# Counting sort by destination: histogram restored on the branch for unsorted edges, and per-engine entries added to the histogram block

A Trainium2 kernel in raw Bass, reviewed for correctness before it was run.

## The reference

~~~python
import numpy as np
import jax
import jax.numpy as jnp
def _softmax(x, axis=-1):
    return jax.nn.softmax(x, axis=axis)
def _gelu(x):
    return jax.nn.gelu(x, approximate=True)
def _silu(x):
    return jax.nn.silu(x)
def _sigmoid(x):
    return jax.nn.sigmoid(x)
def _layernorm(x, axis=-1, eps=1e-05):
    m = jnp.mean(x, axis=axis, keepdims=True)
    v = jnp.var(x, axis=axis, keepdims=True)
    return (x - m) / jnp.sqrt(v + eps)
def _scatter_add(tgt, idx, src, axis=0):
    return tgt.at[idx].add(src)
def _segment_sum(src, seg, n):
    return jax.ops.segment_sum(src, seg, n)
kernel_name = 'mk_gnn_resnorm_d2_gnn_r8_799a5f'
def setup_inputs(seed: int=0):
    np.random.seed(seed)
    _w = jnp.asarray
    def _rec_inputs():
        import jax
        import jax.numpy as jnp
        _gk = jax.random.key(seed)
        x = -0.0007083 + 1.001 * jax.random.normal(jax.random.fold_in(_gk, 1), (6250, 48), jnp.float32)
        src = jax.random.randint(jax.random.fold_in(_gk, 2), (200000,), 0, 6250, jnp.int32)
        dst = jnp.minimum((6250 * jax.random.uniform(jax.random.fold_in(_gk, 3), (200000,)) ** 2.0).astype(jnp.int32), 49999)
        _o = jnp.argsort(dst, stable=True)
        src = src[_o]
        dst = dst[_o]
        edge_attr_40 = jax.random.uniform(jax.random.fold_in(_gk, 12), (200000, 40), jnp.float32, 0.0, 1)
        edge_weight = jax.random.uniform(jax.random.fold_in(_gk, 14), (200000,), jnp.float32, 0.0, 7.99999)
        node_type_119 = jax.random.randint(jax.random.fold_in(_gk, 15), (6250,), 0, 119, jnp.int32)
        node_vec = jax.random.uniform(jax.random.fold_in(_gk, 16), (6250,), jnp.float32, 0.0, 3.99996)
        return (x, src, dst, edge_attr_40, edge_weight, node_type_119, node_vec)
    x, src, dst, edge_attr_40, edge_weight, node_type_119, node_vec = _rec_inputs()
    def _L0_gnn_setup():
        import jax, jax.numpy as jnp
        import numpy as np
        N = 6250
        E = 150000
        H = 48
        RBF = 40
        L = 4
        NELEM = 119
        G = 32
        CUT = 6.0
        def _ln(x, g, b):
            m = x.mean(-1, keepdims=True)
            v = ((x - m) ** 2).mean(-1, keepdims=True)
            return (x - m) * jax.lax.rsqrt(v + 1e-05) * g + b
        key = jax.random.key(seed)
        k = jax.random.split(key, 16)
        s = 0.1
        return {'h': jax.random.normal(k[0], (N, H), jnp.float32), 'edge_index': jax.random.randint(k[1], (2, E), 0, N), 'edge_attr': jax.random.uniform(k[2], (E, RBF), dtype=jnp.float32), 'distances': jax.random.uniform(k[3], (E,), dtype=jnp.float32) * 8.0, 'atom_z': jax.random.randint(k[4], (N,), 0, NELEM), 'node_mult': jax.random.uniform(k[5], (N,), dtype=jnp.float32) * 3.0 + 1.0, 'batch': jnp.sort(jax.random.randint(k[6], (N,), 0, 64)), 'Wq': jax.random.normal(k[7], (L, H, H), jnp.float32) * s, 'gq': jnp.ones((L, H), jnp.float32), 'bq': jnp.zeros((L, H), jnp.float32), 'Wk': jax.random.normal(k[8], (L, H, H), jnp.float32) * s, 'gk': jnp.ones((L, H), jnp.float32), 'bk': jnp.zeros((L, H), jnp.float32), 'Wm': jax.random.normal(k[9], (L, H, H), jnp.float32) * s, 'Wu': jax.random.normal(k[10], (L, 2 * H, H), jnp.float32) * s, 'go': jnp.ones((L, H), jnp.float32), 'bo': jnp.zeros((L, H), jnp.float32), 'F1W': jax.random.normal(k[11], (RBF, H), jnp.float32) * s, 'F1b': jnp.zeros((H,), jnp.float32), 'F2W': jax.random.normal(k[12], (H, H), jnp.float32) * s, 'F2b': jnp.zeros((H,), jnp.float32), 'gn': jnp.ones((H,), jnp.float32), 'bn': jnp.zeros((H,), jnp.float32), 'emb': jax.random.normal(k[13], (NELEM, G), jnp.float32) * 0.01, 'adapt': jax.random.normal(k[14], (G, G), jnp.float32) * 0.01}
    _L0_gnn_all = _L0_gnn_setup()
    _L0_gnn_in = {k: v for k, v in _L0_gnn_all.items() if k in ('Wq', 'gq', 'bq', 'Wk', 'gk', 'bk', 'Wm', 'Wu', 'go', 'bo', 'F1W', 'F1b', 'F2W', 'F2b', 'gn', 'bn', 'emb', 'adapt')}
    del _L0_gnn_all
    def _L1_gnn_setup():
        import jax, jax.numpy as jnp
        import numpy as np
        key = jax.random.key(seed)
        k1, k2 = jax.random.split(key)
        N, C, E = (12500, 48, 200000)
        label_mat = jax.random.uniform(k1, (N, C), dtype=jnp.float32)
        edge_index = jax.random.randint(k2, (2, E), 0, N, dtype=jnp.int64)
        return {'label_mat': label_mat, 'edge_index': edge_index, 'num_nodes': N}
    _L1_gnn_all = _L1_gnn_setup()
    _L1_gnn_in = {k: v for k, v in _L1_gnn_all.items() if k in ()}
    del _L1_gnn_all
    return {'x': x, 'src': src, 'dst': dst, 'edge_attr_40': edge_attr_40, 'edge_weight': edge_weight, 'node_type_119': node_type_119, 'node_vec': node_vec, 'L0_gnn_Wq': _L0_gnn_in['Wq'], 'L0_gnn_gq': _L0_gnn_in['gq'], 'L0_gnn_bq': _L0_gnn_in['bq'], 'L0_gnn_Wk': _L0_gnn_in['Wk'], 'L0_gnn_gk': _L0_gnn_in['gk'], 'L0_gnn_bk': _L0_gnn_in['bk'], 'L0_gnn_Wm': _L0_gnn_in['Wm'], 'L0_gnn_Wu': _L0_gnn_in['Wu'], 'L0_gnn_go': _L0_gnn_in['go'], 'L0_gnn_bo': _L0_gnn_in['bo'], 'L0_gnn_F1W': _L0_gnn_in['F1W'], 'L0_gnn_F1b': _L0_gnn_in['F1b'], 'L0_gnn_F2W': _L0_gnn_in['F2W'], 'L0_gnn_F2b': _L0_gnn_in['F2b'], 'L0_gnn_gn': _L0_gnn_in['gn'], 'L0_gnn_bn': _L0_gnn_in['bn'], 'L0_gnn_emb': _L0_gnn_in['emb'], 'L0_gnn_adapt': _L0_gnn_in['adapt']}
def reference(x, src, dst, edge_attr_40, edge_weight, node_type_119, node_vec, L0_gnn_Wq, L0_gnn_gq, L0_gnn_bq, L0_gnn_Wk, L0_gnn_gk, L0_gnn_bk, L0_gnn_Wm, L0_gnn_Wu, L0_gnn_go, L0_gnn_bo, L0_gnn_F1W, L0_gnn_F1b, L0_gnn_F2W, L0_gnn_F2b, L0_gnn_gn, L0_gnn_bn, L0_gnn_emb, L0_gnn_adapt):
    import jax
    import jax.numpy as jnp
    def _L0_gnn_ref(h, edge_index, edge_attr, distances, atom_z, node_mult, batch, Wq, gq, bq, Wk, gk, bk, Wm, Wu, go, bo, F1W, F1b, F2W, F2b, gn, bn, emb, adapt):
        import jax, jax.numpy as jnp
        import numpy as np
        N = 6250
        E = 150000
        H = 48
        RBF = 40
        L = 4
        NELEM = 119
        G = 32
        CUT = 6.0
        def _ln(x, g, b):
            m = x.mean(-1, keepdims=True)
            v = ((x - m) ** 2).mean(-1, keepdims=True)
            return (x - m) * jax.lax.rsqrt(v + 1e-05) * g + b
        src, dst = (edge_index[0], edge_index[1])
        gate = jax.nn.silu(edge_attr @ F1W + F1b) @ F2W + F2b
        ei = emb[atom_z[src]]
        ej = emb[atom_z[dst]]
        gate = gate + (ei * (ej @ adapt)).sum(-1, keepdims=True)
        cw = jnp.where(distances < CUT, 0.5 * (jnp.cos(jnp.pi * distances / CUT) + 1.0), 0.0)
        mj = node_mult[dst]
        msg = gate * h[dst] * (cw * mj)[:, None]
        agg = jax.ops.segment_sum(msg, src, num_segments=N)
        tot = jnp.clip(jax.ops.segment_sum(mj, src, num_segments=N), 1e-08, None)
        h = _ln(h + agg / tot[:, None], gn, bn)
        logm = jnp.log(jnp.clip(node_mult, 1.0, None))
        for i in range(L):
            Q = _ln(h @ Wq[i], gq[i], bq[i])
            K = _ln(h @ Wk[i], gk[i], bk[i])
            qi = Q[src]
            kj = K[dst]
            score = (qi * kj).sum(-1) + 0.1 * (edge_attr * qi[:, :RBF]).sum(-1) + logm[dst]
            smax = jax.ops.segment_max(score, src, num_segments=N)
            es = jnp.exp(jnp.minimum(score - smax[src], 20.0))
            denom = jax.ops.segment_sum(es, src, num_segments=N)
            alpha = es / (denom[src] + 1e-10)
            m = h[dst] @ Wm[i]
            aggi = jax.ops.segment_sum(alpha[:, None] * m, src, num_segments=N)
            z = jnp.concatenate([h, aggi], axis=-1) @ Wu[i]
            z = jnp.where(z > 0, z, 0.01 * z)
            h = _ln(h + z, go[i], bo[i])
        return h
    def _L1_gnn_ref(label_mat, edge_index, num_nodes):
        import jax, jax.numpy as jnp
        import numpy as np
        row, col = (edge_index[0], edge_index[1])
        self_loop = jnp.arange(num_nodes, dtype=row.dtype)
        row = jnp.concatenate([row, self_loop])
        col = jnp.concatenate([col, self_loop])
        ones = jnp.ones_like(row, dtype=label_mat.dtype)
        deg = jax.ops.segment_sum(ones, row, num_segments=num_nodes)
        deg_inv_sqrt = jnp.where(deg > 0, jax.lax.rsqrt(deg), 0.0)
        norm = deg_inv_sqrt[row] * deg_inv_sqrt[col]
        msgs = label_mat[row] * norm[:, None]
        out = jax.ops.segment_sum(msgs, col, num_segments=num_nodes)
        return out
    edge_index = jnp.stack([src, dst])
    batch0 = jnp.zeros((6250,), jnp.int32)
    x = _layernorm(x + _L0_gnn_ref(x, edge_index, edge_attr_40, edge_weight, node_type_119, node_vec, batch0, L0_gnn_Wq, L0_gnn_gq, L0_gnn_bq, L0_gnn_Wk, L0_gnn_gk, L0_gnn_bk, L0_gnn_Wm, L0_gnn_Wu, L0_gnn_go, L0_gnn_bo, L0_gnn_F1W, L0_gnn_F1b, L0_gnn_F2W, L0_gnn_F2b, L0_gnn_gn, L0_gnn_bn, L0_gnn_emb, L0_gnn_adapt), axis=-1)
    x = _layernorm(x + _L1_gnn_ref(x, edge_index, 6250), axis=-1)
    return x
_drawn_inputs = setup_inputs
def setup_inputs(seed=0):
    import zlib
    import numpy as np
    out = dict(_drawn_inputs(seed))
    spreads = {'L0_gnn_gq': (1.0, 0.2),
     'L0_gnn_bq': (0.0, 0.1),
     'L0_gnn_gk': (1.0, 0.2),
     'L0_gnn_bk': (0.0, 2.0),
     'L0_gnn_go': (1.0, 0.2),
     'L0_gnn_bo': (0.0, 0.1),
     'L0_gnn_F1b': (0.0, 2.0),
     'L0_gnn_F2b': (0.0, 0.468),
     'L0_gnn_gn': (1.0, 0.2),
     'L0_gnn_bn': (0.0, 0.1)}
    factors = {'L0_gnn_emb': 64.0, 'L0_gnn_adapt': 64.0}
    for name, (base, spread) in spreads.items():
        noise = np.random.default_rng([zlib.crc32(name.encode()), seed]).standard_normal(out[name].shape)
        drawn = base * np.exp(spread * noise) if base else spread * noise
        out[name] = jnp.asarray(drawn.astype(out[name].dtype))
    for name, factor in factors.items():
        out[name] = (out[name] * factor).astype(out[name].dtype)
    return out
~~~

## The kernel before

This version passed the check below.

Parts that the change does not touch are left out, as marked.

~~~python
from contextlib import ExitStack
import concourse.bass as bass
from concourse import mybir
F32 = mybir.dt.float32
I32 = mybir.dt.int32
BF16 = mybir.dt.bfloat16
ALU = mybir.AluOpType
ACT = mybir.ActivationFunctionType
AX = mybir.AxisListType.X
P = 128
N = 6250
E = 200000
H = 48
RBF = 40
L = 4
GF = 32
NELEM = 119
NB = (N + P) // P
NN = NB * P
T = 1568
S = P * T
TC = 28
PAIRS = T // TC // 2
ROW = 44
C_CW, C_DST, C_SRC = 40, 41, 42
ST = 50
ZROW = S + P
RT = 8
RPAIRS = T // RT // 2
RQ = 4
RLOOPS = T // RT // RQ
HC = 112
OFF = 64
BIG = 1e30
CUT = 6.0
PI = 3.14159265358979
# ... lines 37 to 50 left out
def build(nc, a):
    root = ExitStack()
    with root:
        def sb(name, shape, dt=F32, ctx=root):
            return ctx.enter_context(nc.sbuf_tensor(name, shape, dt))
        def sem(name, ctx=root):
            return ctx.enter_context(nc.semaphore(name))
        def cleared(sems):
            with nc.Block() as block:
                @block.gpsimd
                def _(pool):
                    for s in sems:
                        nc.gpsimd.sem_clear(s)
        def two(name, ctx=root):
            return [sem(f"{name}{h}", ctx) for h in range(2)]
        bank = [root.enter_context(nc.psum_tensor(f"bank{i}", [P, 512], F32)) for i in range(8)]
        edges = nc.dram_tensor("edges_by_src", (S, ROW), F32, kind="Internal").ap()
        bydst = nc.dram_tensor("edges_by_dst", (S, 2), I32, kind="Internal").ap()
        fill = nc.dram_tensor("fill_rows", (S + NN, H), F32, kind="Internal").ap()
        state = nc.dram_tensor("state_rows", (S + P + 1, ST), F32, kind="Internal").ap()
        nodes = nc.dram_tensor("node_rows", (NN, 2 * H), F32, kind="Internal").ap()
        elems = nc.dram_tensor("element_rows", (NELEM, 2 * GF), F32, kind="Internal").ap()
# ... lines 73 to 87 left out
        with ExitStack() as ctx:
# ... lines 89 to 91 left out
            @block.gpsimd
            def _(pool):
                nc.gpsimd.iota(iota_i[:, :], [[1, P]], base=0, channel_multiplier=0).then_inc(iota_done, 1)
                nc.gpsimd.iota(pidx_i[:, :], [[0, 1]], base=0, channel_multiplier=1).then_inc(iota_done, 1)
# ... lines 96 to 107 left out
        def sort(key):
            tag = "sd"[key]
            keys_in = a["dst_cols" if key else "src_cols"]
            other_in = a["src_cols" if key else "dst_cols"]
            with ExitStack() as sems_ctx, ExitStack() as clear_ctx, ExitStack() as ctx:
                def s_(name, shape, dt=F32):
# ... lines 114 to 138 left out
                pos = [s_(f"pos_{q}", [P, RT], I32) for q in range(RQ)]
                rows = [s_(f"rows_{q}", [P, RT, ROW if key == 0 else 2], F32 if key == 0 else I32)
                        for q in range(RQ)]
                tot = s_("tot", [P, NB])
# ... lines 143 to 149 left out
                clear_ctx.callback(cleared, used)
                loaded, prep, chain = m_("loaded"), m_("prep"), m_("chain")
                hist_in, hist_out = mm_("hist_in"), m_("hist_out")
                hot, hist, prefix = mm_("hot"), mm_("tile_counts"), m_("prefix")
# ... lines 154 to 172 left out
                        lo1[h][:, :, :], iota_b[:, :].unsqueeze(1).broadcast_to([P, RT, P]),
                        lo_b[:, bass.ds(c0, RT)].unsqueeze(2).broadcast_to([P, RT, P]), ALU.is_equal)
                    nc.vector.tensor_tensor(
                        hi1[h][:, :, :], iota_b[:, 0:NB].unsqueeze(1).broadcast_to([P, RT, NB]),
                        hi_b[:, bass.ds(c0, RT)].unsqueeze(2).broadcast_to([P, RT, NB]), ALU.is_equal
                    ).then_inc(hist_in[h], 1)
                def check_order():
                    with nc.Block() as block:
                        @block.sync
                        def _(sp):
                            sp.dma_start(key_i[:, :], keys_in[:, :]).then_inc(loaded, 16)
                            sp.dma_start(oth_i[:, :], other_in[:, :]).then_inc(loaded, 16)
                            line = keys_in.rearrange("p t -> (p t)")
                            last_row = (P - 1) * T
                            sp.wait_ge(next_free, 1)
                            sp.dma_start(part_i[0:P - 1, :],
                                         line[1:1 + last_row].rearrange("(p t) -> p t", t=T)).then_inc(next_in, 16)
                            sp.dma_start(part_i[P - 1:P, 0:T - 1],
                                         line[1 + last_row:S].rearrange("(p t) -> p t", p=1)).then_inc(next_in, 16)
                            sp.wait_ge(paired, 1)
                            sp.dma_start(bydst.rearrange("(p t) f -> p t f", p=P), pairs[:, :, :]
                                         ).then_inc(pairs_out, 16)
                            sp.wait_ge(pairs_out, 16)
                        @block.scalar
                        def _(act):
                            act.wait_ge(loaded, 32)
                            nc.scalar.copy(pairs[:, :, 0], oth_i[:, :])
                            nc.scalar.copy(pairs[:, :, 1], key_i[:, :]).then_inc(paired, 1)
                        @block.tensor
                        def _(pe):
                            pe.wait_ge(falls_in, 1)
                            nc.tensor.matmul(tile_counts[0][:, 0:1], ones[:, :], falls[:, :], start=True, stop=True
                                             ).then_inc(falls_in, 1)
                        @block.vector
                        def _(dve):
                            c = Chain(dve, order_chain)
                            nc.vector.memset(part_i[:, :], NN).then_inc(next_free, 1)
                            dve.wait_ge(loaded, 32)
                            dve.wait_ge(next_in, 32)
                            c.link(nc.vector.tensor_tensor(w_all[:, :], part_i[:, :], key_i[:, :], ALU.is_lt))
                            nc.vector.tensor_reduce(falls[:, :], w_all[:, :], AX, ALU.add).then_inc(falls_in, 1)
                            dve.wait_ge(falls_in, 2)
                            c.link(nc.vector.tensor_copy(unsorted_i[:, :], tile_counts[0][:, 0:1]))
                def histogram():
                    with nc.Block() as block:
                        histogram_block(block)
                def histogram_block(block):
                    if key == 0:
                        @block.sync
                        def _(sp):
                            sp.dma_start(key_i[:, :], keys_in[:, :]).then_inc(loaded, 16)
                            sp.dma_start(oth_i[:, :], other_in[:, :]).then_inc(loaded, 16)
                            sp.dma_start(w_tmp[:, :], a["edge_weight"][:, :]).then_inc(loaded, 16)
                            fill_v = fill[0:S, :].rearrange("(p t) f -> p (t f)", p=P)
                            with sp.Fori(0, T // TC) as i:
                                sp.dma_start(fill_v[:, bass.ds(i * (TC * H), TC * H)], zeros[:, :]
                                             ).then_inc(zero_dma, 16)
                            sp.dma_start(state[S:S + P, :], zeros[:, 0:ST]).then_inc(zero_dma, 16)
                            sp.dma_start(state[ZROW:ZROW + 1, :], zeros[0:1, 0:ST]).then_inc(zero_dma, 16)
                            sp.wait_ge(zero_dma, 16 * (T // TC + 2))
                        @block.scalar
                        def _(act):
                            act.wait_ge(wchain, 9)
                            nc.scalar.activation(w_all[:, :], w_all[:, :], ACT.Sin, bias=half_pi[:, 0:1],
                                                 scale=-PI / CUT).then_inc(sine, 1)
                    @block.tensor
                    def _(pe):
                        pe.wait_ge(prep, 1)
                        nc.tensor.matmul(hist_ps[:, 0:NB], lo1[0][:, 0, :], hi1[0][:, 0, :], start=True, stop=False,
                                         skip_group_check=True).then_inc(hist_out, 1)
                        with pe.Fori(0, RPAIRS) as i:
                            for h in range(2):
                                pe.wait_ge(hist_in[h], i + 1)
                                for j in range(RT):
                                    ins = nc.tensor.matmul(hist_ps[:, 0:NB], lo1[h][:, j, :], hi1[h][:, j, :],
                                                           start=False, stop=False, skip_group_check=True)
                                ins.then_inc(hot[h], 1)
                        pe.wait_ge(prep, 2)
                        nc.tensor.matmul(hist_ps[:, 0:NB], lo1[0][:, 0, :], hi1[0][:, 0, :], start=False, stop=True,
                                         skip_group_check=True).then_inc(hist_out, 1)
                        pe.wait_ge(prep, 3)
                        nc.tensor.matmul(tot_ps[:, 0:NB], ones[:, :], count[key][:, :], start=True, stop=True)
                        nc.tensor.matmul(tot_ps[:, 64:64 + NB], after[:, :], count[key][:, :], start=True,
                                         stop=True).then_inc(prefix, 1)
                    @block.vector
                    def _(dve):
                        c = Chain(dve, chain)
                        w = Chain(dve, wchain)
                        c.link(nc.vector.memset(half_pi[:, :], PI / 2))
                        c.link(nc.vector.memset(lo_b[:, T:T + RT], 0.0))
                        c.link(nc.vector.memset(hi_b[:, T:T + RT], 0.0))
                        c.link(nc.vector.memset(lo1[0][:, 0, :], 0.0))
                        nc.vector.memset(hi1[0][:, 0, :], 0.0).then_inc(prep, 1)
                        dve.wait_ge(prep, 1)
                        if key == 0:
                            dve.wait_ge(loaded, 48)
                            w.link(nc.vector.tensor_single_scalar(w_all[:, :], w_tmp[:, :], 0.5 / CUT, ALU.mult))
                            w.link(nc.vector.tensor_copy(part_i[:, :], w_all[:, :]))
                            w.link(nc.vector.tensor_copy(w_all[:, :], part_i[:, :]))
                            w.link(nc.vector.scalar_tensor_tensor(w_all[:, :], w_all[:, :], -2 * CUT, w_tmp[:, :],
                                                                  ALU.mult, ALU.add))
                            w.link(nc.vector.scalar_tensor_tensor(w_all[:, :], w_all[:, :], -1.0, w_all[:, :],
                                                                  ALU.mult, ALU.max))
                            w.link(nc.vector.tensor_scalar(key_f[:, :], w_all[:, :], -1.0, 2 * CUT, ALU.mult, ALU.add))
                            w.link(nc.vector.tensor_tensor(w_all[:, :], w_all[:, :], key_f[:, :], ALU.min))
                            w.link(nc.vector.tensor_scalar(w_tmp[:, :], w_tmp[:, :], CUT, None, ALU.is_lt))
                            w.link(nc.vector.tensor_scalar(w_all[:, :], w_all[:, :], 0.0, None, ALU.max))
                        c.link(nc.vector.tensor_copy(key_f[:, :], key_i[:, :]))
                        c.link(nc.vector.tensor_single_scalar(part_i[:, :], key_i[:, :], P - 1, ALU.bitwise_and))
                        c.link(nc.vector.tensor_copy(lo_b[:, 0:T], part_i[:, :]))
                        c.link(nc.vector.tensor_single_scalar(part_i[:, :], key_i[:, :], 7, ALU.logical_shift_right))
                        c.link(nc.vector.tensor_copy(hi_b[:, 0:T], part_i[:, :]))
                        dve.wait_ge(hist_out, 1)
                        for h in range(2):
                            nc.vector.sem_inc(hot[h], 1)
                        with dve.Fori(0, RPAIRS) as i:
                            for h in range(2):
                                dve.wait_ge(hot[h], i + 1)
                                one_hot(h, (2 * i + h) * RT)
                        if key == 0:
                            dve.wait_ge(sine, 1)
                            w.link(nc.vector.tensor_scalar(w_all[:, :], w_all[:, :], 0.5, 0.5, ALU.mult, ALU.add))
                            w.link(nc.vector.tensor_tensor(w_all[:, :], w_all[:, :], w_tmp[:, :], ALU.mult))
                        for h in range(2):
                            dve.wait_ge(hot[h], RPAIRS + 1)
                        c.link(nc.vector.memset(lo1[0][:, 0, :], 0.0))
# ... lines 299 to 325 left out
                def rank_block(block):
                    @block.sync
                    def _(sp):
                        krow = a["dst_rows" if key else "src_rows"]
                        def load(i, q):
                            k = RQ * i + q
# ... lines 332 to 337 left out
                        for q in range(RQ):
                            nc.sync.sem_inc(rows_free[q], 1)
                            if q >= 2:
                                sp.wait_ge(keys_used[q % 2], q // 2)
                            load(0, q)
                        with sp.Fori(1, RLOOPS) as i:
                            for q in range(RQ):
                                sp.wait_ge(sent[q], 16 * RT * i)
                                nc.sync.sem_inc(rows_free[q], 1)
                                sp.wait_ge(keys_used[q % 2], (RQ // 2) * i + q // 2)
                                load(i, q)
# ... lines 349 to 351 left out
                    def _(act):
                        with act.Fori(0, RLOOPS) as i:
                            for q in range(RQ):
# ... lines 355 to 359 left out
                                if key == 0:
# ... lines 361 to 364 left out
                                    nc.scalar.copy(rows[q][:, :, C_SRC].bitcast(I32),
                                                   key_i[:, bass.ds(c0, RT)]).then_inc(payload[q], 1)
                                else:
                                    nc.scalar.copy(rows[q][:, :, 0], oth_i[:, bass.ds(c0, RT)])
                                    nc.scalar.copy(rows[q][:, :, 1], key_i[:, bass.ds(c0, RT)]
                                                   ).then_inc(payload[q], 1)
                    @block.gpsimd
                    def _(pool):
                        out = edges if key == 0 else bydst
                        with pool.Fori(0, RLOOPS) as i:
                            for q in range(RQ):
                                pool.wait_ge(pos_ok[q], i + 1)
                                pool.wait_ge(payload[q], i + 1)
                                nc.gpsimd.sem_inc(go, 1)
                                for j in range(RT):
# ... lines 380 to 388 left out
                                pe.wait_ge(hist_in[h], RPAIRS + n)
                                for j in range(RT):
                                    nc.tensor.transpose(bank_bf(turn_ps[h])[:, j * P:(j + 1) * P], lo1[h][:, j, :],
                                                        ident_b[:, :])
                                nc.tensor.matmul(tile_counts[h][:, 0:NB], lo1[h][:, 0, :], hi1[h][:, 0, :],
                                                 start=True, stop=True).then_inc(turned[h], 1)
                                for j in range(1, RT):
                                    ins = nc.tensor.matmul(tile_counts[h][:, j * NB:(j + 1) * NB], lo1[h][:, j, :],
                                                           hi1[h][:, j, :], start=True, stop=True)
                                ins.then_inc(hist[h], 1)
                                pe.wait_ge(turned_sb[h], n)
                                pe.wait_ge(seen_ok[h], n)
                                for j in range(RT):
                                    ins = nc.tensor.matmul(got_ps[h][:, j * NB:(j + 1) * NB],
                                                           lo1T[h][:, j * P:(j + 1) * P], seen[:, j, :],
                                                           start=True, stop=True)
                                ins.then_inc(got[h], 1)
                    @block.vector
                    def _(dve):
                        one_hot(0, 0)
                        per = RQ * (1 + 2 * (RT - 1) + 3)
                        with dve.Fori(0, RLOOPS) as i:
                            c = Chain(dve, rank_chain, per * i)
                            for q in range(RQ):
                                h, n = q % 2, (RQ // 2) * i + q // 2 + 1
                                k = RQ * i + q
                                dve.wait_ge(hist[h], n)
                                dve.wait_ge(key_dma[h], 16 * n)
                                c.link(nc.vector.tensor_copy(seen[:, 0, :], seen[:, RT, :]))
                                for j in range(RT):
                                    add = nc.vector.tensor_tensor(seen[:, j + 1, :], seen[:, j, :],
                                                                  tile_counts[h][:, j * NB:(j + 1) * NB], ALU.add)
                                    add.then_inc(seen_ok[h] if j == RT - 1 else rank_chain, 1)
                                    nc.vector.scalar_tensor_tensor(
                                        junk[:, :], keyrow[h][:, j * P:(j + 1) * P],
                                        key_f[:, bass.ds(k * RT + j, 1)],
                                        before[:, :], ALU.is_equal, ALU.mult, accum_out=within[:, j:j + 1]
                                    ).then_inc(keys_used[h] if j == RT - 1 else rank_chain, 1)
                                    if j == RT - 1:
                                        dve.wait_ge(seen_ok[h], n)
                                        dve.wait_ge(keys_used[h], n)
                                    else:
                                        c.k += 2
                                        dve.wait_ge(rank_chain, c.base + c.k)
                                one_hot(1 - h, (k + 1) * RT)
                                dve.wait_ge(got[h], n)
                                c.link(nc.vector.tensor_tensor(
                                    prod[:, :, :], got_ps[h][:, 0:RT * NB].rearrange("p (j n) -> p j n", j=RT),
                                    hi1[h][:, :, :], ALU.mult))
                                c.link(nc.vector.tensor_reduce(base[:, :], prod[:, :, :], AX, ALU.add))
                                c.link(nc.vector.tensor_tensor(base[:, :], base[:, :], within[:, :], ALU.add))
                                dve.wait_ge(rows_free[q], i + 1)
                                nc.vector.tensor_copy(pos[q][:, :], base[:, :]).then_inc(pos_ok[q], 1)
                            c.last(per)
                if key == 0:
                    histogram()
                    rank()
                else:
                    check_order()
                    with nc.If(nc.values_load(unsorted_i[0:1, 0:1], min_val=0, max_val=S) > 0):
                        rank()
        def bank_bf(b):
            return b[:, :].bitcast(BF16)
        try:
            sort(0)
        except BaseException as e:
            raise e.__context__ or e
        try:
            sort(1)
        except BaseException as e:
            raise e.__context__ or e
        passes(nc, a, root, sb, sem, two, bank, (edges, bydst, fill, state, nodes, elems),
               (iota_f, iota_b, pidx, ident, ones, after, count, first_i, last_i))
NGRP = (NB + 3) // 4
GATE_BANK = 10
def pass_sems(two, sem):
    names = ("row_landed", "fill_landed", "so_stored", "rows_used", "g_used", "qi_ready",
             "prod_done", "s_ready", "coef_ready", "v_done", "so_ready", "flags_ready", "cf_ready")
    d = {n: two(n) for n in names}
    for kind in ("init", "layer", "nbr"):
        d["g_landed", kind] = two(f"g_landed_{kind}")
        d["chain", kind] = sem(f"pass_chain_{kind}")
    return d
def passes(nc, a, root, sb, sem, two, bank, tabs, cst):
    edges, bydst, fill, state, nodes, elems = tabs
    iota_f, iota_b, pidx, ident, ones, after, count, first_i, last_i = cst
    qnodes = nc.dram_tensor("source_rows", (NN, H), F32, kind="Internal").ap()
    NCH = T // TC
    srcf = sb("srcf", [P, T])
    same = sb("same", [P, T])
    logm = sb("logm", [P, T])
    hc = sb("hc", [P, NB, HC])
    GW = 2 * TC * 2 * H
    arena = sb("arena", [P, 2 * GW])
    g_all = arena[:, 0:GW].rearrange("p (a t f) -> p a t f", a=2, t=TC)
    pf_all = arena[:, GW:2 * GW].rearrange("p (a f) -> p a f", a=4)
    x2 = arena[:, 0:GW]
    sq_all = arena[:, GW:2 * GW]
    ns = sb("ns", [P, NB, ST])
    ea = [sb(f"ea{h}", [P, TC, ROW]) for h in range(2)]
    pair_i = [sb(f"pair_i{h}", [P, TC, 2], I32) for h in range(2)]
    qi = [sb(f"qi{h}", [P, H, TC + 1]) for h in range(2)]
    cf = [sb(f"cf{h}", [P, H + 1, TC + 1]) for h in range(2)]
    ce = [sb(f"ce{h}", [P, H + 1, TC + 1]) for h in range(2)]
    v = [sb(f"v{h}", [P, H + 1, TC + 1]) for h in range(2)]
    so = [sb(f"so{h}", [P, TC, ST]) for h in range(2)]
    sc = [sb(f"sc{h}", [P, TC]) for h in range(2)]
    mx = [sb(f"mx{h}", [P, TC + 1]) for h in range(2)]
    k1 = [sb(f"k1{h}", [P, TC + 1]) for h in range(2)]
    d1 = [sb(f"d1{h}", [P, TC]) for h in range(2)]
    d2 = [sb(f"d2{h}", [P, TC]) for h in range(2)]
    es = [sb(f"es{h}", [P, TC]) for h in range(2)]
    pen = sb("pen", [P, TC])
    qc = sb("qc", [P, H])
    vc = sb("vc", [P, H + 1])
    mc = sb("mc", [P, 1])
    kc = sb("kc", [P, 1])
    first_key = sb("first_key", [P, 1], I32)
    prevf = sb("prevf", [P, 1])
    lastf = sb("lastf", [P, 1])
    cont = sb("cont", [P, 1])
# ... lines 510 to 537 left out
    PS = pass_sems(two, sem)
# ... lines 539 to 547 left out
    HALF = TC // 2
# ... lines 549 to 559 left out
    with ExitStack() as ctx:
# ... lines 561 to 567 left out
        block = ctx.enter_context(nc.Block())
        @block.sync
        def _(sp):
            sp.dma_start(emb[0:NELEM, :], a["emb"]).then_inc(sem_rows, 16)
# ... lines 572 to 597 left out
        @block.gpsimd
        def _(pool):
            pool.wait_ge(ee_dma, 16)
            for j in range(NB):
                nc.gpsimd.indirect_dma_start(out=eg[:, j, :], out_offset=None, in_=elems,
# ... lines 603 to 636 left out
    def publish(tag, run, src_rows, parts, sems):
# ... lines 638 to 641 left out
        with ExitStack() as ctx:
            block = ctx.enter_context(nc.Block())
            @block.sync
            def _(sp):
                for cols, values in parts:
# ... lines 647 to 650 left out
            @block.gpsimd
            def _(pool):
                for j in range(NB):
                    nc.gpsimd.indirect_dma_start(
                        out=fill, out_offset=bass.IndirectOffsetOnAxis(ap=first_i[:, j:j + 1], axis=0),
                        in_=src_rows[:, j, :], in_offset=None).then_inc(scattered, 16)
                pool.wait_ge(table, 16 * n_dma * run + 16 * n_dma)
                nc.gpsimd.sem_inc(go, 1)
                nc.gpsimd.indirect_dma_start(
# ... lines 660 to 664 left out
    def edge_pass(kind, run):
        m = PS
        done = {"init": 0, "layer": run + 1, "nbr": L + 1}[kind]
        keyed_done = {"init": 0, "layer": 0, "nbr": 1}[kind]
        rows_v = (bydst if kind == "nbr" else edges).rearrange("(p t) f -> p t f", p=P)
        fill_v = fill[0:S, :].rearrange("(p t) f -> p (t f)", p=P)
        state_v = state[0:S, :].rearrange("(p t) f -> p t f", p=P)
        keyed = kind in ("init", "nbr")
        rbuf = pair_i if kind == "nbr" else ea
        with ExitStack() as ctx:
            block = ctx.enter_context(nc.Block())
            @block.sync
            def _(sp):
                with sp.Fori(0, PAIRS) as i:
# ... lines 679 to 688 left out
            @block.gpsimd
            def _(pool):
                with pool.Fori(0, PAIRS) as i:
                    for h in range(2):
                        n = done * PAIRS + i + 1
                        pool.wait_ge(m["row_landed"][h], 16 * n)
                        pool.wait_ge(m["g_used"][h], n)
                        nc.gpsimd.sem_inc(go, 1)
                        for t in range(TC):
                            if kind == "nbr":
                                idx, src, out = pair_i[h][:, t, 0:1], qnodes, g_all[:, h, t, 0:H]
                            else:
                                idx = ea[h][:, t, C_DST:C_DST + 1].bitcast(I32)
                                src, out = nodes, g_all[:, h, t, :]
# ... lines 703 to 707 left out
            def _(act):
                with act.Fori(0, PAIRS) as i:
                    for h in range(2):
# ... lines 711 to 737 left out
                        act.wait_ge(m["v_done"][h], n)
                        w = H if kind == "nbr" else H + 1
                        if kind == "layer":
                            nc.scalar.copy(so[h][:, :, H + 1], mx[h][:, 1:TC + 1])
# ... lines 742 to 792 left out
            def _(dve):
# ... lines 794 to 799 left out
                with dve.Fori(0, PAIRS) as i:
                    c = Chain(dve, m["chain", kind], (run * PAIRS + i) * per)
                    for h in range(2):
# ... lines 803 to 807 left out
                        if keyed:
                            keys = pair_i[h][:, :, 1] if kind == "nbr" else ea[h][:, :, C_SRC + 1]
                            nc.vector.tensor_copy(srcf[:, bass.ds(k * TC, TC)], keys)
                            nc.vector.tensor_copy(k1[h][:, 0:1], kc[:, :])
# ... lines 812 to 857 left out
                        elif kind == "init":
# ... lines 859 to 893 left out
                            coef = cf
                        else:
                            dve.wait_ge(m["g_landed", kind][h], 16 * TC * (run * PAIRS + i + 1))
                            dve.wait_ge(m["so_ready"][h], n)
# ... lines 898 to 903 left out
                            coef = cf
                        w = H if kind == "nbr" else H + 1
                        c.link(nc.vector.tensor_copy(v[h][:, 0:w, 0], vc[:, 0:w]))
                        dve.wait_ge(m["g_used"][h], n + 1)
# ... lines 908 to 911 left out
                        if keyed:
                            nc.vector.tensor_copy(vc[:, 0:w], v[h][:, 0:w, TC]).then_inc(m["prod_done"][h], 1)
                            dve.wait_ge(m["prod_done"][h], n + 1)
                        else:
                            c.link(nc.vector.tensor_copy(vc[:, 0:w], v[h][:, 0:w, TC]))
                    c.last(per)
# ... lines 918 to 921 left out
    GQ = TC // 4
    et_ready, eat_ready, hp_ready = sem("et_ready"), sem("eat_ready"), sem("hp_ready")
    hid_ready, gate_ready, gate_read = sem("hid_ready"), sem("gate_ready"), sem("gate_read")
    def crossings(tag):
        with ExitStack() as ctx:
            chain, shifted, wanted, turned = (sem(f"{n}_{tag}") for n in
                                              ("cross_chain", "shifted", "last_ready", "cross_ps"))
            block = ctx.enter_context(nc.Block())
            @block.sync
            def _(sp):
                sp.wait_ge(wanted, 1)
# ... lines 933 to 989 left out
    GB = 7
    NG = NB // GB
# ... lines 992 to 994 left out
    FIN = 12
# ... lines 996 to 1056 left out
    T_SEMS = ("agg_ok", "t1", "t1_sb", "z_ok", "var_h", "std_h", "h_ok", "t2", "t2_sb", "qk_ps", "sq_ok",
# ... lines 1058 to 1085 left out
    def turnover(kind, l):
        has_z, has_qk = kind != "init", kind != "last"
        run = 0 if kind == "init" else l + 1
        rz = l
        rq = 0 if kind == "init" else l + 1
        ck = {"init": 0, "layer": l, "last": 0}[kind]
        per = {"init": NG * 17 + 5, "layer": NG * 18 + 5, "last": NG * 22 + 4}[kind]
        def at(r, g):
            return r * NG + g + 1
        with ExitStack() as ctx:
            block = ctx.enter_context(nc.Block(no_gpsimd_drain=True))
            @block.sync
            def _(sp):
                if has_z:
# ... lines 1100 to 1106 left out
                if has_qk:
# ... lines 1108 to 1118 left out
                    sp.wait_ge(node_dma, 16 * NG * (rq + 1))
                    nc.sync.sem_inc(go, 1)
                else:
                    sp.dma_start(xn, a["x_nodes"]).then_inc(x_dma, 16)
                    q_v = qnodes.rearrange("(n p) f -> p n f", p=P)
# ... lines 1124 to 1127 left out
                    sp.wait_ge(node_dma, 16 * NG * (L + 1))
                    nc.sync.sem_inc(go, 1)
            @block.gpsimd
            def _(pool):
                fin_pool(run, 0)
                if has_qk:
                    for g in range(NG):
                        pool.wait_ge(ts["row_ok"], at(rq, g))
                        nc.gpsimd.sem_inc(go, 1)
                        for j in range(g * GB, (g + 1) * GB):
                            nc.gpsimd.indirect_dma_start(
                                out=fill, out_offset=bass.IndirectOffsetOnAxis(ap=first_i[:, j:j + 1], axis=0),
                                in_=rows144[:, j, 0:H], in_offset=None).then_inc(fill_sent, 16)
                    pool.wait_ge(q_dma, 16 * NG * (rq + 1))
                    nc.gpsimd.sem_inc(go, 1)
                    nc.gpsimd.indirect_dma_start(
                        out=qc[:, :], out_offset=None, in_=qnodes,
                        in_offset=bass.IndirectOffsetOnAxis(ap=first_key[:, 0:1], axis=0)).then_inc(qc_got, 16)
                    pool.wait_ge(fill_sent, 16 * NB * (rq + 1))
                    nc.gpsimd.sem_inc(go, 1)
                    pool.wait_ge(qc_got, 16 * (rq + 1))
                    nc.gpsimd.sem_inc(go, 1)
            @block.tensor
# ... lines 1151 to 1199 left out
            def _(act):
# ... lines 1201 to 1231 left out
                for g in range(NG + 1):
                    if g < NG:
                        root("var_h", "std_h", stb[g % 2], at(run, g))
                    if g >= 1:
                        if has_qk:
                            root("var_q", "std_q", stc[(g - 1) % 2], at(rq, g - 1))
                        else:
                            act.wait_ge(ts["var_q"], at(L, g - 1))
                            nc.scalar.activation(stc[(g - 1) % 2][:, 0:GB], stc[(g - 1) % 2][:, 0:GB], ACT.Sqrt
# ... lines 1241 to 1246 left out
            def _(dve):
                fin_dve(dve, run)
                c = Chain(dve, turn_chain[kind], per * ck)
                if has_qk:
# ... lines 1251 to 1256 left out
                    c.link(nc.vector.memset(vc[:, :], 0.0))
                else:
                    c.link(nc.vector.memset(vc[:, :], 0.0))
                    nc.vector.tensor_single_scalar(dis[:, :], count[0][:, :], 1.0, ALU.add).then_inc(deg_root[0], 1)
# ... lines 1261 to 1272 left out
                def aggregate(g):
# ... lines 1274 to 1276 left out
                    if kind == "init":
                        c.link(nc.vector.tensor_single_scalar(iv, wsum, 1e-8, ALU.max))
                    else:
                        c.link(nc.vector.tensor_single_scalar(iv, wsum, 1e-10, ALU.add))
                    c.link(nc.vector.reciprocal(iv, iv))
                    out = blocks(ns[:, :, 0:H] if kind == "init" else xd, g)
                    ins = nc.vector.tensor_tensor(out, blocks(ns[:, :, 0:H], g),
                                                  iv.unsqueeze(2).broadcast_to([P, GB, H]), ALU.mult)
                    if has_z:
                        ins.then_inc(ts["agg_ok"], 1)
                    else:
                        c.link(ins)
                def new_h(g):
# ... lines 1290 to 1298 left out
                def new_h_end(g):
                    x = blocks(ns[:, :, 0:H], g)
                    hh = blocks(hc[:, :, 0:H], g)
                    gg = gn if kind == "init" else gbo
                    ln_b(c, x, GB, stb[g % 2][:, :], ts["std_h"], at(run, g), x)
                    c.link(nc.vector.tensor_tensor(x, x, gg[:, 0:1, :].broadcast_to([P, GB, H]), ALU.mult))
                    ins = nc.vector.tensor_tensor(hh, x, gg[:, 1:2, :].broadcast_to([P, GB, H]), ALU.add)
                    if has_qk:
                        ins.then_inc(ts["h_ok"], 1)
                    else:
                        c.link(ins)
                def rows(g):
                    if has_qk:
                        dve.wait_ge(ts["sq_ok"], at(rq, g))
                        ln_a(c, None, 2 * GB, sqc, stc[g % 2][:, :], ts["var_q"], centred=True)
                    else:
                        x = blocks(xn, g)
                        c.link(nc.vector.tensor_tensor(x, x, blocks(hc[:, :, 0:H], g), ALU.add))
                        ln_a(c, x, GB, sqb, stc[g % 2][:, 0:GB], ts["var_q"])
                def rows_end(g):
                    if has_qk:
# ... lines 1320 to 1330 left out
                        for o in range(2):
# ... lines 1332 to 1334 left out
                            if o == 0:
                                c.link(ins)
                    else:
                        ln_b(c, blocks(xn, g), GB, stc[g % 2][:, 0:GB], ts["std_q"], at(L, g), blocks(x1, g))
                        ins = nc.vector.tensor_tensor(
# ... lines 1340 to 1366 left out
    with ExitStack() as ctx:
        block = ctx.enter_context(nc.Block())
        run = L + 1
        @block.gpsimd
        def _(pool):
            fin_pool(run, 1)
        @block.tensor
# ... lines 1374 to 1382 left out
        def _(dve):
# ... lines 1384 to 1403 left out
            second(NG - 1)
        @block.sync
        def _(sp):
            full = N // P
# ... lines 1408 to 1414 left out
def kernel(**inputs):
# ... lines 1416 to 1447 left out
    aps = {k: nc.dram_tensor(f"in_{k}", v.shape, mybir.dt.from_np(v.dtype), kind="ExternalInput").ap()
           for k, v in arrays.items()}
    aps["out"] = nc.dram_tensor("out_0", (N, H), F32, kind="ExternalOutput").ap()
# ... lines 1451 to 1454 left out
~~~

## The change

The second sort skips its work when the edges already arrive ordered by destination. When they do not, ranking needs per-key counts and prefixes, so `histogram()` now runs before `rank()` inside the `nc.If`. In the histogram block, engines that had no body now get one that waits for the key and companion columns to be loaded. Every engine thus takes part in the block for both sort keys.

~~~diff
--- before.py
+++ after.py
@@ -229,13 +229,26 @@
                                              ).then_inc(zero_dma, 16)
                             sp.dma_start(state[S:S + P, :], zeros[:, 0:ST]).then_inc(zero_dma, 16)
                             sp.dma_start(state[ZROW:ZROW + 1, :], zeros[0:1, 0:ST]).then_inc(zero_dma, 16)
                             sp.wait_ge(zero_dma, 16 * (T // TC + 2))
+                        @block.gpsimd
+                        def _(pool):
+                            pool.wait_ge(loaded, 32)
                         @block.scalar
                         def _(act):
                             act.wait_ge(wchain, 9)
                             nc.scalar.activation(w_all[:, :], w_all[:, :], ACT.Sin, bias=half_pi[:, 0:1],
                                                  scale=-PI / CUT).then_inc(sine, 1)
+                    else:
+                        @block.sync
+                        def _(sp):
+                            sp.wait_ge(loaded, 32)
+                        @block.gpsimd
+                        def _(pool):
+                            pool.wait_ge(loaded, 32)
+                        @block.scalar
+                        def _(act):
+                            act.wait_ge(loaded, 32)
                     @block.tensor
                     def _(pe):
                         pe.wait_ge(prep, 1)
                         nc.tensor.matmul(hist_ps[:, 0:NB], lo1[0][:, 0, :], hi1[0][:, 0, :], start=True, stop=False,
@@ -445,8 +458,9 @@
                     rank()
                 else:
                     check_order()
                     with nc.If(nc.values_load(unsorted_i[0:1, 0:1], min_val=0, max_val=S) > 0):
+                        histogram()
                         rank()
         def bank_bf(b):
             return b[:, :].bitcast(BF16)
         try:
~~~

## The check

The check is the build for the chip, then a run in the instruction-level simulator with its race detector on. The run must end, and the outputs must be finite and agree with the reference within bounds. The ways it can end:

A. it passes
B. a data race: two accesses to the same memory (SBUF, PSUM or DRAM) that nothing orders, a PSUM bank conflict among them
C. a semaphore race: a wait that different increments can meet, or an increment or clear that is not ordered with a wait and can change what the wait sees
D. deadlock or hang: instructions wait on each other for ever, whether the build finds the cycle, the simulator stops, or the run times out
E. NaN or inf turns up in an output or on the way
F. wrong values: finite, but they differ from the reference by more than the check allows
G. a read of memory that was never written or still holds another tile's data, or an access out of bounds
H. the build refuses the kernel: no space, an operand or instruction that the hardware rules do not allow, or a check of the builder such as low-precision accumulation
I. the chip stops the program with an error

## The review, before the run

**Which new code runs.** `setup_inputs` sorts the edges by `dst`. `check_order` counts places where the next key is smaller than the current one, and the last slot is filled with `NN`.

The earlier version confirms that the branch is not taken. Its rank path waits `pe.wait_ge(hist_in[h], RPAIRS + n)` with RPAIRS = 98, while rank's own `one_hot` calls supply no histogram increments. Had the branch run, that version could not have passed, yet it passed. In this check the new `histogram()` and the `else` bodies are therefore built but not executed. The one new instruction that runs is the key 0 `pool.wait_ge(loaded, 32)`.

**The branch if it were taken.**
- `loaded` gets 16 + 16 = 32 in `check_order`, and both ACT and DVE wait for 32 there. The new waits for 32 in the `else` bodies ask for the full total, so they are unambiguous.
- `check_order` uses `order_chain` and the histogram uses `chain`, so the Chain counts start from zero as written.
- Each half of `hist_in` receives 98 from the histogram, and rank waits for 98 + n. The counts now agree.
- - `key_i` and `oth_i` are reused, and `part_i` is overwritten by the histogram, only after the `check_order` block ends.
- The `wchain`, `sine`, `w_tmp` and zero-fill work stays under `key == 0`.

**Build.** No tensors or semaphores are added. `rank()` already places a Block with Fori loops inside the same If. The definitions of `half_pi` and `wchain` for key 1 are not shown, which leaves a small build risk.

**Key 0, semaphore `loaded`: the place that deserves the least trust.** Three DMAs are issued back to back on SP, all on one semaphore:
- `key_i` … `.then_inc(loaded, 16)`
- `oth_i` … `.then_inc(loaded, 16)`
- `w_tmp` … `.then_inc(loaded, 16)`

No wait separates them, and the total is 48. DVE waits `dve.wait_ge(loaded, 48)`, which only all three together can meet. Pool now waits for 32.

The Trainium skill (DMA: Bandwidth & Descriptors) says that completion is not FIFO per issuing engine. It also says that DMAs in flight which share a semaphore can fill one another's count. So 32 can be reached by keys + companions, keys + weights, companions + weights, or partial increments from all three. The wait does not identify the two loads it seems to name. Issue order on SP does not settle it.

Pool reads nothing in this block, so no stale data follows and the numbers stay right. A detector that checks whether a wait's threshold names a unique set of increments would still object.

The surrounding code keeps to that discipline. `next_in` is separate from `loaded`, and `key_dma`, `rows_used` and `g_landed` are split by half. Waits on groups of DMAs ask for the full count, as in `16 * (T // TC + 2)` and `16 * RT * i`. The new wait is the visible exception.

**Other orderings.**
- Clearing `loaded`: Pool clears after the blocks end, and DVE has seen 48 by then, so the clear stays ordered with every increment.
- Deadlock: 32 is always reached on the way to 48, so Pool cannot hang.
- PSUM: the `hist_ps`, `tot_ps` and `tile_counts` accesses are unchanged on the executed path.
- Numerics, indices and initialisation on the executed path are unchanged, so E, F and G have little support.

The open question is whether the detector accepts a partial wait that guards no data, or treats DMAs on one queue as ordered. Either would let this pass.

Chances: A 33%, B 3%, C 53%, D 3%, E 0.5%, F 1%, G 1%, H 5%, I 0.5%.

Forecast: C

## The result

The version failed with a semaphore race.

~~~text
SemaphoreRace: Pool (I-278) waits for semaphore $103 loaded_s >= 32, which can be met by SP (I-91) (incremented it to 16), SP (I-92) (incremented it to 32) and also by SP (I-92) (incremented it to 32), SP (I-93) (incremented it to 48): on hardware the wait may pass after either.
~~~

## The repair

A later version passed the same check. Against the failing version:

~~~diff
--- before.py
+++ after.py
@@ -224,21 +224,18 @@
                             sp.dma_start(oth_i[:, :], other_in[:, :]).then_inc(loaded, 16)
                             sp.dma_start(w_tmp[:, :], a["edge_weight"][:, :]).then_inc(loaded, 16)
                             fill_v = fill[0:S, :].rearrange("(p t) f -> p (t f)", p=P)
                             with sp.Fori(0, T // TC) as i:
                                 sp.dma_start(fill_v[:, bass.ds(i * (TC * H), TC * H)], zeros[:, :]
                                              ).then_inc(zero_dma, 16)
                             sp.dma_start(state[S:S + P, :], zeros[:, 0:ST]).then_inc(zero_dma, 16)
                             sp.dma_start(state[ZROW:ZROW + 1, :], zeros[0:1, 0:ST]).then_inc(zero_dma, 16)
                             sp.wait_ge(zero_dma, 16 * (T // TC + 2))
-                        @block.gpsimd
-                        def _(pool):
-                            pool.wait_ge(loaded, 32)
                         @block.scalar
                         def _(act):
                             act.wait_ge(wchain, 9)
                             nc.scalar.activation(w_all[:, :], w_all[:, :], ACT.Sin, bias=half_pi[:, 0:1],
                                                  scale=-PI / CUT).then_inc(sine, 1)
                     else:
                         @block.sync
                         def _(sp):
                             sp.wait_ge(loaded, 32)
~~~

## Why

**The lines.** For key 0 the SP body issues three loads in a row, each with `.then_inc(loaded, 16)`: into `key_i`, into `oth_i`, and into `w_tmp`. No wait stands between them. The change added a GPSIMD body to the same block whose only instruction is `pool.wait_ge(loaded, 32)`.

**The arithmetic.** The three loads bring `loaded` to 48 in total. A threshold of 32 is two loads' worth, and any two of the three supply it.

The message shows this. SP I-91, I-92 and I-93 take the semaphore to 16, 32 and 48, which matches the three loads in code order: keys, companions, weights. Pool's I-278 can pass on I-91 with I-92, or on I-92 with I-93. In the second case the key load has not been counted. The wait therefore does not mean "keys and companions are in", although 32 is the sum of those two loads.

Issue order on SP does not repair this. The Trainium skill (DMA: Bandwidth & Descriptors) says that completion is not in order per issuing engine. It also says that DMAs in flight on one semaphore fill each other's counts, because each engine's share adds 1. Mixtures finer than the message's two pairs are therefore possible too.

**Why the neighbouring waits stand.** `dve.wait_ge(loaded, 48)` asks for everything that has been added, so one set of increments alone can meet it. On the key 1 path `check_order` adds only 16 + 16, so 32 is the full total. ACT and DVE already wait for 32 there in the version that passed. The difference between the two keys is the third load into `w_tmp`.

**The repair.** It deletes the three lines of the key 0 GPSIMD body, and the printed diff changes nothing else. The run passed, so that wait was the only cause.

This is a cure, not a silencing of the check. Pool did nothing after the wait inside the block, so the wait protected no read and its removal loses no ordering that the printed code relies on. In the printed part of `rank_block`, Pool takes its data behind `pos_ok` and `payload`.

Raising the threshold to 48 would also make the wait unambiguous (not run).

**What had nothing to do with it.** The `else` bodies and the new `histogram()` call inside the `nc.If` stay in the version that passed.

**What is not settled.** The reference sorts the edges by `dst`, so the branch for unsorted edges should not be taken. The passing run then says that the `else` bodies and the key 1 histogram build, but not that they run correctly. Whether the simulator would also accept a threshold of 48 in the Pool body is not shown.

## On a chip

The wait can pass early on a chip, since the Trainium skill says that DMAs in flight on one semaphore fill one another's counts and do not finish in issue order. In this code no wrong data would be expected to follow, because the Pool body reads nothing after the wait and DVE holds its work on the loaded columns for the full 48; this rests on the skill page and the printed code, not on a run on a chip.

## The review in hindsight

The review was right, and the message bears out its deciding step: it added up the increments on `loaded` for key 0, got 48, and found that 32 "can be reached by keys + companions, keys + weights, companions + weights, or partial increments from all three". It also saw that no stale data follows, and kept the question whether the detector objects to a wait that guards nothing as its main doubt. The run answers that question: it does.

One step is worded wrongly. To show that the branch is not taken, the review says that "rank's own `one_hot` calls supply no histogram increments". The printed `one_hot` ends in `.then_inc(hist_in[h], 1)`, so rank's first call does raise `hist_in[0]` to 1. The conclusion survives because PE's first wait asks for 98 + 1 = 99, and DVE then waits on `hist[h]` before it makes another call.

## What to carry to other kernels

When a wait on a DMA semaphore is added, total every increment that can be outstanding on that semaphore on that path, and check that only one set of them can reach the threshold. If several DMAs are in flight on it, wait for the full count or give the ones that matter their own semaphore; issue order on one queue does not help. Do the sum again for each variant of a shared block: here the same 32 was the full count for one sort key and two thirds of it for the other. An ambiguous wait failed this check even though it guarded no data.
